# A change to a kernel

A Trainium2 kernel in raw Bass. Each change is traced through the code before it is run; then its result is given, and at the end why.

## The inputs

From the reference program:

~~~python
kernel_name = 'mk_seq_postln_d1_jaxref_r2_bc0283'
_drawn_inputs = setup_inputs
def setup_inputs(seed: int=0):
    np.random.seed(seed)
    _w = jnp.asarray
    def _L0_attn_setup():
        import jax, jax.numpy as jnp
        import numpy as np
        import math
        HIDDEN = 512
        N_HEADS = 16
        HEAD = HIDDEN // N_HEADS
        key = jax.random.key(seed)
        k1, k2, k3 = jax.random.split(key, 3)
        encodings = jax.random.normal(k1, (2, 1024, HIDDEN), dtype=jnp.float32)
        W_attn = jax.random.normal(k2, (HIDDEN, 3 * HIDDEN), dtype=jnp.float32) * 0.02
        b_attn = jnp.zeros((3 * HIDDEN,), dtype=jnp.float32)
        W_out = jax.random.normal(k3, (HIDDEN, HIDDEN), dtype=jnp.float32) * 0.02
        b_out = jnp.zeros((HIDDEN,), dtype=jnp.float32)
        return {'encodings': encodings, 'W_attn': W_attn, 'b_attn': b_attn, 'W_out': W_out, 'b_out': b_out}
    _L0_attn_in = _L0_attn_setup()
    def _L0_ffn_setup():
        import jax, jax.numpy as jnp
        import numpy as np
        CAPACITY_FACTOR = 0.5
        key = jax.random.key(seed)
        ks = jax.random.split(key, 5)
        B, S, D, F = (4, 2048, 512, 2048)
        scale_in = 1.0 / np.sqrt(D)
        scale_ff = 1.0 / np.sqrt(F)
        return {'hidden_states': jax.random.normal(ks[0], (B, S, D), dtype=jnp.float32), 'w_router': jax.random.normal(ks[1], (D,), dtype=jnp.float32) * scale_in, 'W1': jax.random.normal(ks[2], (D, F), dtype=jnp.float32) * scale_in, 'b1': jnp.zeros((F,), dtype=jnp.float32), 'W2': jax.random.normal(ks[3], (F, D), dtype=jnp.float32) * scale_ff, 'b2': jnp.zeros((D,), dtype=jnp.float32)}
    _L0_ffn_in = _L0_ffn_setup()
    _d = {'L0_attn_encodings': _L0_attn_in['encodings'], 'L0_attn_W_attn': _L0_attn_in['W_attn'], 'L0_attn_b_attn': _L0_attn_in['b_attn'], 'L0_attn_W_out': _L0_attn_in['W_out'], 'L0_attn_b_out': _L0_attn_in['b_out'], 'L0_ffn_w_router': _L0_ffn_in['w_router'], 'L0_ffn_W1': _L0_ffn_in['W1'], 'L0_ffn_b1': _L0_ffn_in['b1'], 'L0_ffn_W2': _L0_ffn_in['W2'], 'L0_ffn_b2': _L0_ffn_in['b2']}
    _x0 = _d['L0_attn_encodings']
    _d['L0_attn_encodings'] = jax.random.normal(jax.random.fold_in(jax.random.key(seed), 1), (8, 1024, 512), dtype=_x0.dtype)
    del _x0
    return _d
def setup_inputs(seed=0):
    import zlib
    import numpy as np
    out = dict(_drawn_inputs(seed))
    spreads = {'L0_attn_b_attn': (0.0, 0.1),
     'L0_attn_b_out': (0.0, 0.1),
     'L0_ffn_b1': (0.0, 0.513),
     'L0_ffn_b2': (0.0, 0.358)}
    factors = {'L0_attn_W_attn': 2.955}
    for name, (base, spread) in spreads.items():
        noise = np.random.default_rng([zlib.crc32(name.encode()), seed]).standard_normal(out[name].shape)
        drawn = base * np.exp(spread * noise) if base else spread * noise
        out[name] = jnp.asarray(drawn.astype(out[name].dtype))
    for name, factor in factors.items():
        out[name] = (out[name] * factor).astype(out[name].dtype)
    return out
~~~

## The kernel

This version passes the check below. Parts that the changes do not touch are left out, as marked.

~~~python
from contextlib import ExitStack
import concourse.bass as bass
from concourse import mybir
F32 = mybir.dt.float32
F32R = mybir.dt.float32r
BF16 = mybir.dt.bfloat16
U32 = mybir.dt.uint32
ALU = mybir.AluOpType
ACT = mybir.ActivationFunctionType
AX = mybir.AxisListType.X
P = 128
B = 8
N = 1024
D = 512
F = 2048
H = 16
HD = 32
HG = 4
KT = D // P
FT = F // P
TT = N // P
SCALE = float(HD) ** -0.5
NEG = -1.0e30
BIG = 3.0e38
EPS = 1e-5
U = 8 * B
BEATS = 16
A_AT = ((0.0, 8.5), (8.5, 30.0))
B_AT = ((28.0, 36.5), (36.5, 58.0))
F_LAG = (1.6, 1.6)
A_BANKS = (0, 1, 2)
B_BANKS = (3, 4)
PV_BANK = 5
D_BANKS = (6, 7)
UP_BANKS = (0, 1)
DOWN_BANK = 2
LAG = 2
FF_PE, FF_ACT, FF_DVE, FF_EVERY = 64 * 16 + 28, 64 * 16 + 31, 64 * 16 + 32, 4
def unit(u):
    return u // 8, u // 2 % 4, u % 2
def ksteps(u):
    return 4 * (u % 2 + 1)
def ksteps_before(u):
    return 12 * (u // 2) + 4 * (u % 2)
def tiles_before(u):
    return 4 * ksteps_before(u)
def chunks(u):
    c = u % 2
    some = [((h_,), qt, 0, 512, 0) for qt in range(4) for h_ in range(4)] if c else []
    last = [((0, 1, 2, 3), 0), ((0, 1), 1), ((2, 3), 1)] + [((h_,), qt) for qt in (2, 3) for h_ in range(4)]
    return some + [(hh, qt, 512 * c, P * (qt + 1), c) for hh, qt in last]
def added(u, k):
    return 10 * (u // 2) + 3 * (u % 2) + k - 1 if 1 <= k < ksteps(u) else None
def added_before(u):
    return 10 * (u // 2) + 3 * (u % 2)
def diag(u, k):
    i = k - 4 * (u % 2)
    return 4 * u + i if i >= 0 else None
def width(u, k):
    return 512 - max(0, k - 4 * (u % 2)) * P
def dense_jobs(slot):
    jobs = []
    i = slot // 2
    o = slot - 10
    out = [("O", o // 8, o % 8)] if 0 <= o < 8 * (B - 1) else []
    if slot % 2 == 0:
        if 0 <= slot < U:
            jobs += [("K", i, 1), ("V", i // 2, i % 2 * 2), ("V", i // 2, i % 2 * 2 + 1)]
    elif 0 <= slot + 1 < U:
        jobs += [("K", i + 1, 0), ("Q", slot + 1), ("Q", slot + 2)]
# ... lines 71 to 83 left out
PIECES = {"K": [1] * 12, "Q": [1] * 12, "V": [1] * 12, "O": [1] * 13, "T": [2], "S": [1], "N": [4], "C": [4] * 4}
TICKS = 54
FIRST_SLOT, LAST_SLOT = -2, U + 5
def earliest(job):
    if job[0] == "N":
        return 14 if job[1] % 2 else 10
    if job[0] == "O" and job[1] == B - 1:
        return (8, 0, 4, 8, 12, 0, 4, 8)[job[2]]
    if job[0] == "T":
        return 2 * job[1]
    if job[0] == "S":
        return 7 if job[1] == B - 1 else 0
    return 0
class Table:
    def __init__(self):
        self.number, self.beat, self.start, self.pieces, self.ended = {}, {}, {}, {}, {}
        self.order = []
        self.first, self.last = FIRST_SLOT * BEATS, LAST_SLOT * BEATS
        for slot in range(FIRST_SLOT, LAST_SLOT):
# ... lines 103 to 120 left out
        self.nat, self.packs, self.freed = {}, {}, {}
        for job in self.order:
# ... lines 123 to 141 left out
        for job in self.order:
# ... lines 143 to 163 left out
    def streams(self):
        self.tiles, self.formed, self.products = {}, {}, {}
        ring = []
        for u in range(U):
# ... lines 168 to 171 left out
                p = u // 2 * 2 * BEATS + at + (end - at) * sum(work[:j]) / sum(work)
                ring.append((p, ("A", u, j, x)))
            ring.append((u // 2 * 2 * BEATS + end + F_LAG[u % 2], ("F", u)))
            at, end = B_AT[u % 2]
            work = [168 + 0.87 * width(u, t // 4) for t in range(4 * ksteps(u))]
            for t in range(4 * ksteps(u)):
                p = u // 2 * 2 * BEATS + at + (end - at) * sum(work[:t]) / sum(work)
# ... lines 179 to 193 left out
    def vector_in(self, n):
        now = self.ended.get(n, [])
        return [j for j in self.ended.get(n - 1, []) if j[0] in "KQT"] + [
            j for j in self.ended.get(n - 2, []) if j[0] == "N"] + [j for j in now if j[0] in "OCS"]
    def x_half(self, job):
        if job[0] == "K":
            return job[1] // 4, job[2]
        if job[0] == "Q":
            return job[1] // 8, job[1] % 2
        return job[1] // 2, job[2] // 2
    def ring_in(self, n):
        return [(j, x) for p, j, x in self.ring.get(n, ())]
    def score_tiles(self, n):
        return [x for p, x in self.tiles.get(n, ())]
    def steps_formed(self, n):
        return [x[:2] for x in self.score_tiles(n) if x[2] == 3]
    def pv_steps(self, n):
        return self.products.get(n, [])
def count_ranks(e, s, cs, score, srow, cmpb, t):
    rk = cs["rk"]
# ... lines 214 to 227 left out
    p, rk, rku, lst, sg = b % 2, cs["rk"], cs["rku"], cs["lst"], cs["sg"]
# ... lines 229 to 238 left out
def store_ranks(e, s, cs, b, t, lD):
    p = b % 2
    if t == 0:
        e.wait_ge(s["rank_list"], b + 1)
    e.indirect_dma_start(lD[:, :], bass.IndirectOffsetOnAxis(ap=cs["rku"][:, p, t:t + 1], axis=0),
                         cs["lst"][:, p, t, :], None).then_inc(s["lst", p], 16)
def ff_steps(first, n):
    i, rest = divmod(n - first, FF_EVERY)
    return [i] if n >= first and rest == 0 else []
def ff_later(first, last):
    done = -(-(last - first) // FF_EVERY)
    assert 11 <= done < FT
    return [(b, i) for b in range(B) for i in range(FT + LAG) if b or i >= done]
def layer(nc, s, args, dr, cs, out):
    T = Table()
    x, xt, wqkv, wo, bat, b_out, w_router, W1, b1, W2, b2 = args
    with ExitStack() as st:
        def sb(name, shape, dt):
            return st.enter_context(nc.sbuf_tensor(name, shape, dt))
        with ExitStack() as ff:
            def over(name, shape, dt):
                return ff.enter_context(nc.sbuf_tensor(name, shape, dt))
            def weight(name):
                return over(name, [P, F], F32R)
# ... lines 263 to 276 left out
            G = over("G", [P, 2, 512], F32)
        with ExitStack() as ff:
            def place(name, size):
                ff.enter_context(nc.sbuf_tensor(name, [P, size], F32))
            def raw(name):
                return ff.enter_context(nc.sbuf_tensor(name, [P, F], F32))
            place("r0", 4 * 1024)
            Wo_raw = raw("Wo_raw")
            Wk_raw = ff.enter_context(nc.sbuf_tensor("Wk_raw", [P, 1024], F32))
            Wv_raw = ff.enter_context(nc.sbuf_tensor("Wv_raw", [P, 1024], F32))
            x_raw = ff.enter_context(nc.sbuf_tensor("x_raw", [P, KT, N], F32))
# ... lines 288 to 296 left out
            srow0 = ff.enter_context(nc.sbuf_tensor("srow0", [P, N], F32))
            cmpb0 = ff.enter_context(nc.sbuf_tensor("cmpb0", [P, N], BF16))
        with ExitStack() as ff:
            ff.enter_context(nc.sbuf_tensor("r6", [P, 6 * 1024], F32))
            W1r0, W1r1, W1r2 = [ff.enter_context(nc.sbuf_tensor(f"W1r{k}", [P, F], F32)) for k in range(3)]
# ... lines 302 to 309 left out
        xT = (sb("xTh", [P, KT, N], F32R), xTl)
        CB = sb("CB", [P, D], F32R)
        Qp = sb("Qp", [98, 4, 4, 512], F32R)
        Kp = sb("Kp", [98, 4, 4, 512], F32R)
        V = sb("V", [P, 6, 2, 256], F32)
        acc = sb("Pa", [P, 2, HG, 512], F32)
        P3 = sb("P3", [P, HG, 512], F32)
        nat = sb("nat", [P, 3, 2, 512], F32R)
# ... lines 318 to 320 left out
        xb = sb("xb", [P, 2, D], F32)
# ... lines 322 to 325 left out
        ones = sb("ones", [P, P], F32R)
# ... lines 327 to 332 left out
        li = sb("li", [P, 2, 4, 2], U32)
        b1c = sb("b1c", [P, FT], F32)
        st2, mv2, rs2 = sb("st2", [P, 4, 6], F32), sb("mv2", [P, 4, 2], F32), sb("rs2", [P, 4, 1], F32)
        hg = (hg0, hg1)
# ... lines 337 to 344 left out
        PS = st.enter_context(nc.psum_tensor("PS", [P, 8, 512], F32))
        PO = PS[:, PV_BANK, :]
# ... lines 347 to 352 left out
        def bank(job):
            return PS[:, D_BANKS[T.number[job] % 2], :]
        def done(job):
            return s["d_mm"], T.number[job] + 1
        def freed(job):
            name, value = T.freed[job]
            return s[name], value
        def packed(job):
            return s["nat", T.nat[job] % 3], 48 * (T.nat[job] // 3 + 1)
        def steps_done(u):
            return s["pv"], ksteps_before(u + 1)
        def tiles_read(u, k):
            return s["b_mm"], tiles_before(u) + 4 * k
        def formed(u, k):
            return s["b_exp"], tiles_before(u) + 4 * k + 4
        last_x = max(T.x_users[B - 1, c] for c in range(2))
        last_o = T.number["O", B - 1, TT - 1]
        def summed(u):
            return done(("N", u))
        def o_number(job):
            return job[1] * TT + job[2]
        def probs(u, k):
            if k == 0:
                return acc[:, u % 2, :, :]
            a = added(u, k) % 3
            return Pm[:, a, :, :] if a < 2 else P3[:, :, :]
        Wkf = [w.rearrange("p j k n -> p (j k n)") for w in Wk]
        Wvf = [w.rearrange("p k n -> p (k n)") for w in Wv]
        load_w = {T.beat["K", i - 1, 1] + 1: i for i in range(1, 4 * B)}
        load_v = {T.beat["V", q - 1, 3] + 1: q for q in range(1, 2 * B)}
        load_x = {BEATS * 8 * b - (21 if c else 30): (b, c) for b in range(1, B) for c in range(2)}
        load_x[T.first] = (0, 1)
        w_first, v_first = -6, -9
        o_beat, o_conv, o_load, t_load = T.o_beat, T.o_conv, T.o_load, T.t_load
        o_store = {}
        for u in range(U):
# ... lines 389 to 403 left out
        def sync(e):
            def ff_load(c):
                if c < 4:
                    e.dma_start(ff_raw[c][:, :], W1[c * P:c * P + P, :]).then_inc(s["rw", c], 16)
                else:
                    e.dma_start(ff_raw[c][:, :].rearrange("p (k n) -> p k n", k=4), W2[c - 4]).then_inc(s["rw", c], 16)
            def load_scores(b):
                e.wait_ge(s["rank_list"], b)
                e.wait_ge(s["scd"], 16 * (b + 1))
                e.dma_start(srow7[:, :], scD[b].rearrange("(a n) -> a n", a=1).broadcast_to([P, N])
                            ).then_inc(s["srow7"], 16)
            def load_list(b):
                e.wait_ge(s["lst", b % 2], 16 * TT * (b // 2 + 1))
                if b >= 2:
                    for t in range(4):
                        e.wait_ge(s["fo", t], 16 * (b - 1))
                e.dma_start(li[:, b % 2, :, :], lD[b, 0]).then_inc(s["li", b % 2], 16)
            def x_half(b, c):
                if b:
                    e.wait_ge(s["d_mm"], T.x_users[b - 1, c] + 1)
                e.dma_start(x_raw[:, :, c * 512:c * 512 + 512], xt[b, c]).then_inc(s["xraw", c], 16)
            def w_raw(i):
                e.dma_start(Wk_raw[:, :], wqkv[i]).then_inc(s["w_in"], 16)
            def v_raw(q):
                e.dma_start(Wv_raw[:, :], wqkv[4 + q]).then_inc(s["v_in"], 16)
            def store(item, parts, sem):
                for k in range(2):
                    e.dma_start(wD[item, :, 1024 * k:1024 * k + 1024], parts[k].bitcast(F32)).then_inc(sem, 16)
            def load(item, parts, sem):
                for k in range(2):
                    e.dma_start(parts[k].bitcast(F32), wD[item, :, 1024 * k:1024 * k + 1024]).then_inc(sem, 16)
            x_half(0, 0)
            w_raw(0)
            e.dma_start(cs["battn"][:], bat).then_inc(s["bias"], 16)
            x_half(0, 1)
            v_raw(0)
            e.wait_ge(s["ones"], 4)
            for n in range(T.first, T.last):
                if n == w_first:
                    e.wait_ge(s["w_split"], 1)
                    store(0, Wkf, s["w_st"])
                if n == w_first + 1:
                    e.dma_start(Wo_raw[:, :], wo).then_inc(s["wo_in"], 16)
                    e.dma_start(wrB[:], w_router.rearrange("(a n) -> a n", a=1).broadcast_to([P, D])
                                ).then_inc(s["rows"], 16)
                    e.dma_start(crow, b_out.rearrange("(a n) -> a n", a=1)).then_inc(s["rows"], 16)
                if n == v_first + 2:
                    e.wait_ge(s["v_split"], 1)
                    store(4, Wvf, s["v_st"])
                if n in load_x and n > T.first:
                    x_half(*load_x[n])
                if n in load_w:
                    i = load_w[n]
                    e.wait_ge(*done(("K", i - 1, 1)))
                    e.wait_ge(s["w_st"], 32 * min(i, 4))
                    if i < 4:
                        w_raw(i)
                    else:
                        load(i % 4, Wkf, s["w_in"])
                if n in load_v:
                    q = load_v[n]
                    e.wait_ge(*done(("V", q - 1, 3)))
                    e.wait_ge(s["v_st"], 32 * min(q, 2))
                    if q < 2:
                        v_raw(q)
                    else:
                        load(4 + q % 2, Wvf, s["v_in"])
                if n - 7 in load_w and load_w[n - 7] < 4:
                    i = load_w[n - 7]
                    e.wait_ge(s["w_split"], i + 1)
                    store(i, Wkf, s["w_st"])
                if n - 7 in load_v and load_v[n - 7] < 2:
                    q = load_v[n - 7]
                    e.wait_ge(s["v_split"], q + 1)
                    store(4 + q, Wvf, s["v_st"])
                for a, x_ in T.ring_in(n - 1):
# ... lines 480 to 560 left out
        def gpsimd(e):
            e.memset(cs["identf"][:], 0.0).then_inc(s["c0"], 1)
            e.memset(maskA[:], 0.0).then_inc(s["c0"], 1)
            e.memset(cs["half"][:], -0.5).then_inc(s["c0"], 1)
            e.memset(cs["ltri"][:], 1.0).then_inc(s["c0"], 1)
            e.memset(cs["minus"][:], -1.0).then_inc(s["c0"], 1)
            e.wait_ge(s["c0"], 5)
            e.affine_select(out=cs["identf"][:], in_=cs["identf"][:], compare_op=ALU.not_equal, fill=1.0, base=0,
                            pattern=[[-1, P]], channel_multiplier=1).then_inc(s["c0"], 1)
            m = maskA[:, 512 - P:512]
            e.affine_select(out=m, in_=m, compare_op=ALU.is_ge, fill=NEG, base=0,
                            pattern=[[-1, P]], channel_multiplier=1).then_inc(s["c0"], 1)
            e.affine_select(out=cs["ltri"][:], in_=cs["ltri"][:], compare_op=ALU.is_gt, fill=0.0, base=0,
                            pattern=[[-1, P]], channel_multiplier=1).then_inc(s["c0"], 1)
            e.iota(cs["tok"][:], pattern=[[P, TT]], base=0, channel_multiplier=1).then_inc(s["c0"], 1)
            links = 0
            def gather(b):
                e.wait_ge(s["li", b % 2], 16 * (b // 2 + 1))
                if b == 1:
                    e.wait_ge(*summed(U - 1))
                if b >= 2:
                    e.wait_ge(s["f2"], 4 * (b - 1))
                for t in range(4):
                    e.indirect_dma_start(hg[b % 2][:, t, :], None, hD[0:b * N + N, :],
                                         bass.IndirectOffsetOnAxis(ap=li[:, b % 2, t, 0:1], axis=0)
                                         ).then_inc(s["hg", b % 2], 16)
            for n in range(T.first, T.last):
                for u, k in T.steps_formed(n):
# ... lines 589 to 637 left out
            for b in range(B):
# ... lines 639 to 648 left out
                for t in range(4):
                    e.wait_ge(s["f3"], 4 * b + t + 1)
                    e.indirect_dma_start(outf, bass.IndirectOffsetOnAxis(ap=li[:, b % 2, t, 0:1], axis=0), ys[t],
                                         None).then_inc(s["fo", t], 16)
            for t in range(4):
                e.wait_ge(s["fo", t], 16 * B)
        def scalar(e):
            e.preload_act_table_set("natural_log_exp_and_others")
            def split_w(i):
                e.wait_ge(s["w_in"], 16 * (i + 1))
                for j in range(2):
                    o = 512 * j
                    e.activation(Wkf[0][:, o:o + 512], Wk_raw[:, o:o + 512], ACT.Copy,
                                 scale=1.0 if j else SCALE).then_inc(s["w_hi"], 1)
            def split_v(q):
                e.wait_ge(s["v_in"], 16 * (q + 1))
                e.activation(Wvf[0], Wv_raw[:, :], ACT.Copy).then_inc(s["v_hi"], 1)
            def split_x(b, c, half):
                e.wait_ge(s["xraw", c], 16 * (b + 1))
                k, o = 2 * half, c * 512
                e.activation(xT[0][:, k:k + 2, o:o + 512], x_raw[:, k:k + 2, o:o + 512],
                             ACT.Copy).then_inc(s["x_hi"], 1)
            def ff_split(c, a, z):
                e.wait_ge(s["rw", c], 16)
                e.activation(ff_hi[c][:, a:z], ff_raw[c][:, a:z], ACT.Copy).then_inc(s["whi2"], 1)
            def turn(b, t):
                e.wait_ge(s["ht"], 4 * (b - 1) + t + 1)
                e.wait_ge(s["up"], FT * b)
                e.activation(hT[:, 0, :, t * P:t * P + P], PS[:, D_BANKS[t % 2], :].rearrange("p (k n) -> p k n", k=KT),
                             ACT.Copy).then_inc(s["hthi"], 1)
            def ff_step(b, i):
                if i < FT:
                    j = b * FT + i
                    e.wait_ge(s["up"], j + 1)
                    if j == 0:
                        e.wait_ge(s["fc"], 16)
                    if j >= 2:
                        e.wait_ge(s["glo"], j - 1)
                    e.activation(G[:, j % 2, :], PS[:, UP_BANKS[j % 2], :], ACT.Gelu_apprx_tanh,
                                 bias=b1c[:, i:i + 1]).then_inc(s["gelu"], 1)
                if b == 0 and i in w2_step:
                    ff_split(w2_step[i], 0, F)
                if i == FT - 1 and b + 1 < B:
                    for t in range(4):
                        turn(b + 1, t)
            split_x(0, 0, 0)
            split_x(0, 0, 1)
            split_w(0)
            for n in range(T.first, T.last):
                if n == v_first:
                    split_v(0)
# ... lines 700 to 791 left out
        def vector(e):
            links = [0]
            def link(ins):
                links[0] += 1
                ins.then_inc(s["v_link"], 1)
            def linked():
                e.wait_ge(s["v_link"], links[0])
# ... lines 799 to 816 left out
            def shift_out(j, u):
                src = PS[0:16, A_BANKS[j % 3], 0:P]
                e.wait_ge(s["a_mm"], j + 1)
                if u:
                    e.wait_ge(s["shift"], 32 * u)
                link(e.tensor_copy(shs[:, 0, :], src))
                linked()
                e.tensor_tensor(shs[:, 1, :], src, shs[:, 0, :].bitcast(F32), ALU.subtract).then_inc(s["a_max"], 1)
            def scores_out(j, b):
                e.wait_ge(s["a_mm"], j + 1)
                if b:
                    e.wait_ge(s["scd"], 16 * b)
                e.tensor_copy(sct[:, :], PS[0:TT, A_BANKS[j % 3], 0:P]).then_inc(s["a_max"], 1)
            def ring_entry(j, x_):
                if x_[0] == "F":
                    shift_out(j, x_[1])
                elif x_[0] == "S":
                    scores_out(j, x_[1])
                else:
                    max_piece(j, *x_[1:])
            def evacuate(job):
# ... lines 838 to 857 left out
                elif job[0] == "N":
# ... lines 859 to 862 left out
                    e.wait_ge(s["o_cp"], u + 1)
                    e.tensor_tensor(part, src, part, ALU.mult).then_inc(s["ev_v"], 1)
                elif job[0] == "C":
                    e.wait_ge(*done(job))
# ... lines 867 to 870 left out
                    linked()
                    e.tensor_tensor(CB[96:97, :], crow, CB[0:1, :].bitcast(F32), ALU.subtract).then_inc(s["ev_v"], 1)
                else:
                    o = o_number(job)
                    y = xb[:, o % 2, :]
                    e.wait_ge(*done(job))
                    e.wait_ge(s["xb", o % 2], 16 * (o // 2 + 1))
                    e.tensor_tensor(y, src, y, ALU.add).then_inc(s["ev_v"], 1)
                    e.wait_ge(*freed(job))
                    link(e.bn_stats(lst_[:, o % 2, :], y))
            def split_w(i):
                for j in range(2):
                    o = 512 * j
                    e.wait_ge(s["w_hi"], 2 * i + j + 1)
                    ins = e.scalar_tensor_tensor(out=Wkf[1][:, o:o + 512], in0=Wk_raw[:, o:o + 512],
                                                 scalar=1.0 if j else SCALE, in1=Wkf[0][:, o:o + 512].bitcast(F32),
                                                 op0=ALU.mult, op1=ALU.subtract)
                ins.then_inc(s["w_split"], 1)
            def split_v(q):
                e.wait_ge(s["v_hi"], q + 1)
                e.tensor_tensor(Wvf[1], Wv_raw[:, :], Wvf[0].bitcast(F32), ALU.subtract).then_inc(s["v_split"], 1)
            def split_x(b, c, k):
                o = c * 512
                e.wait_ge(s["x_hi"], 2 * (2 * b + c) + k // 2 + 1)
                e.tensor_tensor(xT[1][:, k, o:o + 512], x_raw[:, k, o:o + 512],
                                xT[0][:, k, o:o + 512].bitcast(F32), ALU.subtract).then_inc(s["x_lo"], 1)
            def ff_split(c, a, z, number):
                e.wait_ge(s["whi2"], number)
                e.tensor_tensor(ff_lo[c][:, a:z], ff_raw[c][:, a:z], ff_hi[c][:, a:z].bitcast(F32),
                                ALU.subtract).then_inc(s["wlo2"], 1)
            def turn(b, t):
                e.wait_ge(s["hthi"], 4 * (b - 1) + t + 1)
                dst = hT[:, 0, :, t * P:t * P + P]
                e.tensor_tensor(hT[:, 1, :, t * P:t * P + P], PS[:, D_BANKS[t % 2], :].rearrange("p (k n) -> p k n", k=KT),
                                dst.bitcast(F32), ALU.subtract).then_inc(s["htlo"], 1)
            def take(b):
                if b == 0:
                    e.wait_ge(s["fc"], 32)
                for t in range(4):
                    e.wait_ge(s["dn"], 4 * (FT * b + FT - 1) + t + 1)
                    if b:
                        e.wait_ge(s["fo", t], 16 * b)
                    e.tensor_tensor(ys[t], PS[:, DOWN_BANK + t, :], b2B[:], ALU.add).then_inc(s["f1"], 1)
            def add_up(b):
                for t in range(4):
                    e.wait_ge(s["f1"], 4 * b + t + 1)
                    e.scalar_tensor_tensor(out=ys[t], in0=ys[t], scalar=li[:, b % 2, t, 1:2].bitcast(F32),
                                           in1=hg[b % 2][:, t, :], op0=ALU.mult, op1=ALU.add).then_inc(s["f2"], 1)
            def measure(b):
                for t in range(4):
                    e.wait_ge(s["f2"], 4 * b + t + 1)
                    e.bn_stats(st2[:, t, :], ys[t]).then_inc(s["fst"], 1)
                for t in range(4):
                    e.wait_ge(s["fst"], 4 * b + t + 1)
                    e.bn_aggr(mv2[:, t, :], st2[:, t, :]).then_inc(s["fmv"], 1)
            def normalise(b):
                for t in range(4):
                    e.wait_ge(s["frs"], 4 * b + t + 1)
                    e.tensor_scalar(ys[t], ys[t], mv2[:, t, 0:1], rs2[:, t, 0:1], ALU.subtract,
                                    ALU.mult).then_inc(s["f3"], 1)
            def ff_step(b, i):
                if i < FT:
                    j = b * FT + i
                    e.wait_ge(s["gelu"], j + 1)
                    if j == 0:
                        e.wait_ge(*summed(U - 1))
                    if j >= 3:
                        e.wait_ge(s["dn"], 4 * (j - 2))
                    e.tensor_copy(Gs[:, j % 3, 0, :], G[:, j % 2, :]).then_inc(s["ghi"], 1)
                    e.wait_ge(s["ghi"], j + 1)
                    e.tensor_tensor(Gs[:, j % 3, 1, :], G[:, j % 2, :], Gs[:, j % 3, 0, :].bitcast(F32),
                                    ALU.subtract).then_inc(s["glo"], 1)
                if b == 0 and i in w2_step:
                    c = w2_step[i]
                    ff_split(c, 0, F, 8 + c - 3)
                if i == FT - 1 and b + 1 < B:
                    for t in range(4):
                        turn(b + 1, t)
                if b + 1 < B:
                    r = i if b else i - 3
                    if r == 0:
                        e.wait_ge(s["srow7"], 16 * (b + 1))
                    if 0 <= r < TT:
                        count_ranks(e, s, cs, sc[:, b + 1, :], srow7, cmpb7, r)
                    elif r == TT:
                        list_ranks(e, s, cs, b + 1)
                if i == FT + LAG - 1:
                    take(b)
                if b and i < 3:
                    (add_up, measure, normalise)[i](b - 1)
            e.memset(CB[:, :].bitcast(F32), 0.0).then_inc(s["ones"], 1)
            e.memset(ones[:, :].bitcast(F32), 1.0).then_inc(s["ones"], 1)
            e.memset(cs["rk"][:, 0, 0:1], 0.0).then_inc(s["ones"], 1)
            e.memset(Kp[96:98, :, :, :].bitcast(F32), 1.0).then_inc(s["ones"], 1)
            for k in range(KT):
                split_x(0, 0, k)
            split_w(0)
            e.wait_ge(s["bias"], 16)
            e.tensor_scalar(bA[:, 0:4], bA[:, 0:4], SCALE, None, ALU.mult).then_inc(s["b_scaled"], 1)
            e.wait_ge(s["c0"], 9)
            for n in range(T.first, T.last):
                some = T.ring_in(n)
                todo = T.vector_in(n)
                if n == v_first:
                    split_v(0)
# ... lines 976 to 981 left out
                for j in o_conv.get(n - 1, ()):
# ... lines 983 to 985 left out
                    e.tensor_tensor(Os[:, 1, :, :], Ot[:, :, :], Os[:, 0, :, :].bitcast(F32),
                                    ALU.subtract).then_inc(s["os"], 1)
                for j in o_beat.get(n - 1, ()):
                    o = o_number(j)
# ... lines 990 to 1015 left out
                if n in (2 * BEATS + 6, 2 * BEATS + 7):
# ... lines 1017 to 1019 left out
                    e.tensor_tensor(Wo[1][:, k:k + 2, :], Wo_rawk[:, k:k + 2, :], Wo[0][:, k:k + 2, :].bitcast(F32),
                                    ALU.subtract).then_inc(s["wo_lo"], 1)
                if n in w1_lo:
                    c, h_ = w1_lo[n]
# ... lines 1024 to 1030 left out
        def tensor(e):
            def wait_ready(job):
                kind, d = job[0], T.number[job]
                if kind in "KQV":
                    b, c = T.x_half(job)
                    e.wait_ge(s["x_lo"], KT * (2 * b + c + 1))
                    name, r, split = ("v", job[1], 2) if kind == "V" else ("w", job[1] if kind == "K" else job[1] // 2, 4)
                    if r < split:
                        e.wait_ge(s[name + "_split"], r + 1)
                    else:
                        e.wait_ge(s[name + "_in"], 16 * split + 32 * (r + 1 - split))
                elif kind == "N":
                    u = job[1]
                    e.wait_ge(s["padd"], 2 * added_before(u + 1))
                elif kind == "C":
                    e.wait_ge(s["wo_in"], 16)
                    e.wait_ge(s["bias"], 16)
                elif kind == "T":
                    e.wait_ge(s["hg", 0], 64)
                elif kind == "S":
                    e.wait_ge(s["score"], TT * (job[1] + 1))
                else:
                    e.wait_ge(s["os"], o_number(job) + 1)
                    if o_number(job) == 0:
                        e.wait_ge(s["wo_lo"], 2)
                        e.wait_ge(*freed(("C",)))
                if d >= 2:
                    e.wait_ge(*freed(T.order[d - 2]))
            def dense(job, k):
# ... lines 1060 to 1062 left out
                if kind in "KQ":
                    term, kt = divmod(k, KT)
                    wh, xh = ((0, 0), (1, 0), (0, 1))[term]
                    c = job[2] if kind == "K" else job[1] % 2
                    ins = e.matmul(to, Wk[wh][:, 1 if kind == "K" else 0, kt, :], xT[xh][:, kt, c * 512:c * 512 + 512],
                                   start=k == 0, stop=k == 11)
                elif kind == "V":
                    for n_ in (2 * k, 2 * k + 1):
# ... lines 1071 to 1114 left out
            def transpose_maxima(j, u):
                e.wait_ge(s["a_max"], T.ring_no["A", u, len(chunks(u)) - 1] + 1)
                e.wait_ge(s["a_max"], j - 2)
                e.transpose(PS[0:16, A_BANKS[j % 3], 0:P], nm[:, u % 2, u % 2, :, :].rearrange("p h t -> p (h t)"),
                            cs["identf"][:]).then_inc(s["a_mm"], 1)
            def transpose_scores(j, b):
                e.wait_ge(s["score"], TT * (b + 1))
                e.wait_ge(s["a_max"], j - 2)
                e.transpose(PS[0:TT, A_BANKS[j % 3], 0:P], sc[:, b, :], cs["identf"][:]).then_inc(s["a_mm"], 1)
            def ring_entry(j, x_):
                if x_[0] == "F":
                    transpose_maxima(j, x_[1])
                elif x_[0] == "S":
                    transpose_scores(j, x_[1])
                else:
                    a_piece(j, *x_[1:])
            def b_tile(u, k, h_):
                i, c = u // 2, u % 2
                j = tiles_before(u) + 4 * k + h_
                w = width(u, k)
                if k == 0 and h_ == 0:
                    e.wait_ge(s["shift"], 32 * (u + 1))
                if j >= 2:
                    e.wait_ge(s["b_exp"], j - 1)
                e.matmul(PS[:, B_BANKS[j % 2], 0:w], Kp[0:98, (2 * i + k // 4) % 4, h_, k % 4 * P:k % 4 * P + P],
                         Qp[0:98, u % 4, h_, 512 - w:512], start=True, stop=True).then_inc(s["b_mm"], 1)
# ... lines 1141 to 1156 left out
            def turn(b, t):
                e.wait_ge(s["hg", b % 2], 64 * (b // 2 + 1))
                i = 4 * (b - 1) + t
                if i < 2:
                    e.wait_ge(*freed(T.order[-1 - i]))
                else:
                    e.wait_ge(s["htlo"], i - 1)
                for k in range(KT):
                    ins = e.transpose(PS[:, D_BANKS[t % 2], k * P:k * P + P], hg[b % 2][:, t, k * P:k * P + P],
                                      cs["identf"][:])
                ins.then_inc(s["ht"], 1)
# ... lines 1168 to 1182 left out
            def down(b, f):
                j = b * FT + f
                e.wait_ge(s["glo"], j + 1)
                if j == 0:
                    e.wait_ge(s["b_exp"], tiles_before(U))
                    e.wait_ge(s["o_cp"], U)
                if b == 0 and f % 4 == 0:
                    e.wait_ge(s["wlo2"], 9 + f // 4)
                for t in range(4):
                    if f == 0 and b:
                        e.wait_ge(s["f1"], 4 * (b - 1) + t + 1)
                    for n_, (gh, wh) in enumerate(((0, 0), (1, 0), (0, 1))):
                        ins = e.matmul(PS[:, DOWN_BANK + t, :], Gs[:, j % 3, gh, t * P:t * P + P],
                                       W2p[wh][f // 4][:, f % 4, :], start=f == 0 and n_ == 0,
                                       stop=f == FT - 1 and n_ == 2)
                    ins.then_inc(s["dn"], 1)
            def ff_step(b, i):
                if i < FT:
                    up(b, i)
                if FT - 1 <= i <= FT and b + 1 < B:
                    for t in range(2):
                        turn(b + 1, 2 * (i - FT + 1) + t)
                if i >= LAG:
                    down(b, i - LAG)
            e.wait_ge(s["ones"], 4)
            for n in range(T.first, T.last):
                for i in ff_steps(FF_PE, n):
                    ff_step(0, i)
                pieces = [x_ for x_ in T.pieces[n] if x_[0][0] != "N"]
                todo = [(p - n, 0, (j, x_)) for p, j, x_ in T.ring.get(n, ())]
# ... lines 1213 to 1223 left out
            block.scalar(scalar)
            block.vector(vector)
            block.tensor(tensor)
SEMAPHORES = ("c0", "bias", "b_scaled", "w_in", "w_hi", "w_split", "w_st", "v_in", "v_hi", "v_split", "v_st", "wo_in",
              "wo_hi", "wo_lo", "x_hi", "x_lo", "ones", "rows", "d_mm", "ev_v", "ev_a", "kq_hi", "a_mm", "a_max",
              "shift", "b_mm", "b_exp", "keep", "padd", "pv", "o_cp", "nln", "rinv", "ot", "os_hi", "os",
              "lmva", "rs", "hset", "oset", "score", "sge", "sig", "scd", "srow", "srow7", "rank_list", "v_link", "v_rank", "p_link",
              "wlo2", "whi2", "fc", "f1", "f2", "f3", "fmv", "fst", "frs", "f_link", "ht", "t_hi", "hthi", "htlo", "up", "gelu",
              "ghi", "glo", "dn")
SLOTTED = {"xraw": 2, "of_st": 2, "nat": 3, "ost": 2, "hst": 2, "xb": 2, "lst": 2, "rw": 8, "li": 2, "hg": 2, "fo": 4}
def program(nc, x, xt, wqkv, wo, bat, b_out, w_router, W1, b1, W2, b2, out):
    dr = {
        "wqkv": nc.dram_tensor("wqkv_s", [6, P, 2048], F32).ap(),
        "h": nc.dram_tensor("h_s", [B * N, D], F32).ap(),
        "list": nc.dram_tensor("list_s", [B * N, 2], U32).ap(),
        "sc": nc.dram_tensor("sc_s", [B, N], F32).ap(),
        "o": nc.dram_tensor("o_s", [B, P, KT, N], F32).ap(),
    }
    with ExitStack() as ctx:
        s = {name: ctx.enter_context(nc.semaphore("s_" + name)) for name in SEMAPHORES}
        for name, n in SLOTTED.items():
            for k in range(n):
                s[name, k] = ctx.enter_context(nc.semaphore(f"s_{name}_{k}"))
        def sb(name, shape, dt):
            return ctx.enter_context(nc.sbuf_tensor(name, shape, dt))
        cs = {
            "identf": sb("identf", [P, P], F32),
            "ltri": sb("ltri", [P, P], BF16), "tok": sb("tok", [P, TT], U32), "battn": sb("battn", [P, 12], F32),
            "half": sb("half", [P, 2], F32), "minus": sb("minus", [P, TT], F32),
            "sc": sb("sc", [P, B, TT], F32), "sg": sb("sg", [P, B, TT], F32),
            "rk": sb("rk", [P, 3, TT], F32), "rku": sb("rku", [P, 2, TT], U32), "lst": sb("lst", [P, 2, TT, 2], U32),
            "rank_n": 0,
        }
        layer(nc, s, (x, xt, wqkv, wo, bat, b_out, w_router, W1, b1, W2, b2), dr, cs, out)
def kernel(**inputs):
# ... lines 1259 to 1275 left out
    for name, a in laid:
        a = np.ascontiguousarray(a)
        arrays[f"in_{name}"] = a
        args.append(nc.dram_tensor(f"in_{name}", a.shape, mb.dt.from_np(a.dtype), kind="ExternalInput").ap())
    args.append(nc.dram_tensor("out_0", (8, 1024, 512), mb.dt.float32, kind="ExternalOutput").ap())
# ... lines 1281 to 1284 left out
~~~

## The check

Each version is built for the chip and then run in the instruction-level simulator with its race detector on. The run must end, and the outputs must be finite and agree with the reference within bounds. A version can fail by a data race, a semaphore race, a deadlock, NaN or inf, wrong values, a read of memory that it has not written, or a refusal by the build. The simulator fills memory that was never written with NaN and refuses most reads of bytes that still belong to an earlier tile.

## Change 1, to the kernel above

~~~diff
--- before.py
+++ after.py
@@ -63,8 +63,10 @@
     i = slot // 2
     o = slot - 10
     out = [("O", o // 8, o % 8)] if 0 <= o < 8 * (B - 1) else []
-    if slot % 2 == 0:
-        if 0 <= slot < U:
+    if slot == -1:
+        jobs += [("Q", 0), ("K", 0, 0), ("V", 0, 0), ("V", 0, 1), ("Q", 1), ("K", 0, 1)]
+    elif slot % 2 == 0:
+        if 0 < slot < U:
             jobs += [("K", i, 1), ("V", i // 2, i % 2 * 2), ("V", i // 2, i % 2 * 2 + 1)]
     elif 0 <= slot + 1 < U:
         jobs += [("K", i + 1, 0), ("Q", slot + 1), ("Q", slot + 2)]
@@ -367,6 +369,8 @@
             return s["b_exp"], tiles_before(u) + 4 * k + 4
         last_x = max(T.x_users[B - 1, c] for c in range(2))
         last_o = T.number["O", B - 1, TT - 1]
+        def x_high(b, c, k):
+            return (s["x_hi"], 2 * (2 * b + c - 1) + k // 2 + 1) if b or c else (s["x0_hi"], k + 1)
         def summed(u):
             return done(("N", u))
         def o_number(job):
@@ -381,8 +385,8 @@
         load_w = {T.beat["K", i - 1, 1] + 1: i for i in range(1, 4 * B)}
         load_v = {T.beat["V", q - 1, 3] + 1: q for q in range(1, 2 * B)}
         load_x = {BEATS * 8 * b - (21 if c else 30): (b, c) for b in range(1, B) for c in range(2)}
-        load_x[T.first] = (0, 1)
-        w_first, v_first = -6, -9
+        load_x[-15] = (0, 1)
+        w_first, v_first, wo_at = T.beat["K", 0, 0] + 4, -13, 8
         o_beat, o_conv, o_load, t_load = T.o_beat, T.o_conv, T.o_load, T.t_load
         o_store = {}
         for u in range(U):
@@ -423,7 +427,10 @@
                     e.wait_ge(s["d_mm"], T.x_users[b - 1, c] + 1)
                 e.dma_start(x_raw[:, :, c * 512:c * 512 + 512], xt[b, c]).then_inc(s["xraw", c], 16)
             def w_raw(i):
-                e.dma_start(Wk_raw[:, :], wqkv[i]).then_inc(s["w_in"], 16)
+                if i == 0:
+                    e.dma_start(Wk_raw[:, 512:1024], wqkv[0, :, 512:1024]).then_inc(s["w_in"], 16)
+                else:
+                    e.dma_start(Wk_raw[:, :], wqkv[i]).then_inc(s["w_in"], 16)
             def v_raw(q):
                 e.dma_start(Wv_raw[:, :], wqkv[4 + q]).then_inc(s["v_in"], 16)
             def store(item, parts, sem):
@@ -432,25 +439,26 @@
             def load(item, parts, sem):
                 for k in range(2):
                     e.dma_start(parts[k].bitcast(F32), wD[item, :, 1024 * k:1024 * k + 1024]).then_inc(sem, 16)
-            x_half(0, 0)
+            e.dma_start(Wk_raw[:, 0:512], wqkv[0, :, 0:512]).then_inc(s["wq_in"], 16)
+            for k in range(KT):
+                e.dma_start(x_raw[:, k, 0:512], xt[0, 0, :, k, :]).then_inc(s["x0", k], 16)
             w_raw(0)
             e.dma_start(cs["battn"][:], bat).then_inc(s["bias"], 16)
+            v_raw(0)
             x_half(0, 1)
-            v_raw(0)
-            e.wait_ge(s["ones"], 4)
             for n in range(T.first, T.last):
                 if n == w_first:
-                    e.wait_ge(s["w_split"], 1)
+                    e.wait_ge(s["w_split"], 2)
                     store(0, Wkf, s["w_st"])
-                if n == w_first + 1:
+                if n == wo_at:
                     e.dma_start(Wo_raw[:, :], wo).then_inc(s["wo_in"], 16)
                     e.dma_start(wrB[:], w_router.rearrange("(a n) -> a n", a=1).broadcast_to([P, D])
                                 ).then_inc(s["rows"], 16)
                     e.dma_start(crow, b_out.rearrange("(a n) -> a n", a=1)).then_inc(s["rows"], 16)
-                if n == v_first + 2:
+                if n == wo_at + 2:
                     e.wait_ge(s["v_split"], 1)
                     store(4, Wvf, s["v_st"])
-                if n in load_x and n > T.first:
+                if n in load_x and load_x[n][0] > 0:
                     x_half(*load_x[n])
                 if n in load_w:
                     i = load_w[n]
@@ -470,7 +478,7 @@
                         load(4 + q % 2, Wvf, s["v_in"])
                 if n - 7 in load_w and load_w[n - 7] < 4:
                     i = load_w[n - 7]
-                    e.wait_ge(s["w_split"], i + 1)
+                    e.wait_ge(s["w_split"], 2 * i + 2)
                     store(i, Wkf, s["w_st"])
                 if n - 7 in load_v and load_v[n - 7] < 2:
                     q = load_v[n - 7]
@@ -573,6 +581,10 @@
             e.affine_select(out=cs["ltri"][:], in_=cs["ltri"][:], compare_op=ALU.is_gt, fill=0.0, base=0,
                             pattern=[[-1, P]], channel_multiplier=1).then_inc(s["c0"], 1)
             e.iota(cs["tok"][:], pattern=[[P, TT]], base=0, channel_multiplier=1).then_inc(s["c0"], 1)
+            e.memset(CB[:, :].bitcast(F32), 0.0).then_inc(s["ones"], 1)
+            e.memset(ones[:, :].bitcast(F32), 1.0).then_inc(s["ones"], 1)
+            e.memset(cs["rk"][:, 0, 0:1], 0.0).then_inc(s["ones"], 1)
+            e.memset(Kp[96:98, :, :, :].bitcast(F32), 1.0).then_inc(s["ones"], 1)
             links = 0
             def gather(b):
                 e.wait_ge(s["li", b % 2], 16 * (b // 2 + 1))
@@ -654,17 +666,20 @@
                 e.wait_ge(s["fo", t], 16 * B)
         def scalar(e):
             e.preload_act_table_set("natural_log_exp_and_others")
-            def split_w(i):
-                e.wait_ge(s["w_in"], 16 * (i + 1))
-                for j in range(2):
+            def split_w(i, parts=(0, 1)):
+                for j in parts:
                     o = 512 * j
+                    if i == 0 and j == 0:
+                        e.wait_ge(s["wq_in"], 16)
+                    else:
+                        e.wait_ge(s["w_in"], 16 * (i + 1))
                     e.activation(Wkf[0][:, o:o + 512], Wk_raw[:, o:o + 512], ACT.Copy,
                                  scale=1.0 if j else SCALE).then_inc(s["w_hi"], 1)
             def split_v(q):
                 e.wait_ge(s["v_in"], 16 * (q + 1))
                 e.activation(Wvf[0], Wv_raw[:, :], ACT.Copy).then_inc(s["v_hi"], 1)
             def split_x(b, c, half):
-                e.wait_ge(s["xraw", c], 16 * (b + 1))
+                e.wait_ge(s["xraw", c], 16 * (b + c))
                 k, o = 2 * half, c * 512
                 e.activation(xT[0][:, k:k + 2, o:o + 512], x_raw[:, k:k + 2, o:o + 512],
                              ACT.Copy).then_inc(s["x_hi"], 1)
@@ -691,9 +706,11 @@
                 if i == FT - 1 and b + 1 < B:
                     for t in range(4):
                         turn(b + 1, t)
-            split_x(0, 0, 0)
-            split_x(0, 0, 1)
-            split_w(0)
+            split_w(0, (0,))
+            for k in range(KT):
+                e.wait_ge(s["x0", k], 16)
+                e.activation(xT[0][:, k, 0:512], x_raw[:, k, 0:512], ACT.Copy).then_inc(s["x0_hi"], 1)
+            split_w(0, (1,))
             for n in range(T.first, T.last):
                 if n == v_first:
                     split_v(0)
@@ -878,20 +895,19 @@
                     e.tensor_tensor(y, src, y, ALU.add).then_inc(s["ev_v"], 1)
                     e.wait_ge(*freed(job))
                     link(e.bn_stats(lst_[:, o % 2, :], y))
-            def split_w(i):
-                for j in range(2):
+            def split_w(i, parts=(0, 1)):
+                for j in parts:
                     o = 512 * j
                     e.wait_ge(s["w_hi"], 2 * i + j + 1)
-                    ins = e.scalar_tensor_tensor(out=Wkf[1][:, o:o + 512], in0=Wk_raw[:, o:o + 512],
-                                                 scalar=1.0 if j else SCALE, in1=Wkf[0][:, o:o + 512].bitcast(F32),
-                                                 op0=ALU.mult, op1=ALU.subtract)
-                ins.then_inc(s["w_split"], 1)
+                    e.scalar_tensor_tensor(out=Wkf[1][:, o:o + 512], in0=Wk_raw[:, o:o + 512],
+                                           scalar=1.0 if j else SCALE, in1=Wkf[0][:, o:o + 512].bitcast(F32),
+                                           op0=ALU.mult, op1=ALU.subtract).then_inc(s["w_split"], 1)
             def split_v(q):
                 e.wait_ge(s["v_hi"], q + 1)
                 e.tensor_tensor(Wvf[1], Wv_raw[:, :], Wvf[0].bitcast(F32), ALU.subtract).then_inc(s["v_split"], 1)
             def split_x(b, c, k):
                 o = c * 512
-                e.wait_ge(s["x_hi"], 2 * (2 * b + c) + k // 2 + 1)
+                e.wait_ge(*x_high(b, c, k))
                 e.tensor_tensor(xT[1][:, k, o:o + 512], x_raw[:, k, o:o + 512],
                                 xT[0][:, k, o:o + 512].bitcast(F32), ALU.subtract).then_inc(s["x_lo"], 1)
             def ff_split(c, a, z, number):
@@ -958,17 +974,16 @@
                     take(b)
                 if b and i < 3:
                     (add_up, measure, normalise)[i](b - 1)
-            e.memset(CB[:, :].bitcast(F32), 0.0).then_inc(s["ones"], 1)
-            e.memset(ones[:, :].bitcast(F32), 1.0).then_inc(s["ones"], 1)
-            e.memset(cs["rk"][:, 0, 0:1], 0.0).then_inc(s["ones"], 1)
-            e.memset(Kp[96:98, :, :, :].bitcast(F32), 1.0).then_inc(s["ones"], 1)
+            split_w(0, (0,))
             for k in range(KT):
                 split_x(0, 0, k)
-            split_w(0)
+            split_w(0, (1,))
             e.wait_ge(s["bias"], 16)
             e.tensor_scalar(bA[:, 0:4], bA[:, 0:4], SCALE, None, ALU.mult).then_inc(s["b_scaled"], 1)
-            e.wait_ge(s["c0"], 9)
             for n in range(T.first, T.last):
+                if n == 0:
+                    e.wait_ge(s["c0"], 9)
+                    e.wait_ge(s["ones"], 4)
                 some = T.ring_in(n)
                 todo = T.vector_in(n)
                 if n == v_first:
@@ -1031,12 +1046,14 @@
         def tensor(e):
             def wait_ready(job):
                 kind, d = job[0], T.number[job]
-                if kind in "KQV":
+                if job == ("Q", 0):
+                    e.wait_ge(s["w_hi"], 1)
+                elif kind in "KQV":
                     b, c = T.x_half(job)
                     e.wait_ge(s["x_lo"], KT * (2 * b + c + 1))
                     name, r, split = ("v", job[1], 2) if kind == "V" else ("w", job[1] if kind == "K" else job[1] // 2, 4)
                     if r < split:
-                        e.wait_ge(s[name + "_split"], r + 1)
+                        e.wait_ge(s[name + "_split"], r + 1 if kind == "V" else 2 * r + 2)
                     else:
                         e.wait_ge(s[name + "_in"], 16 * split + 32 * (r + 1 - split))
                 elif kind == "N":
@@ -1064,6 +1081,13 @@
                     term, kt = divmod(k, KT)
                     wh, xh = ((0, 0), (1, 0), (0, 1))[term]
                     c = job[2] if kind == "K" else job[1] % 2
+                    if job == ("Q", 0):
+                        if term == 0:
+                            e.wait_ge(*x_high(0, 0, kt))
+                        elif term == 2:
+                            e.wait_ge(s["x_lo"], kt + 1)
+                        elif kt == 0:
+                            e.wait_ge(s["w_split"], 1)
                     ins = e.matmul(to, Wk[wh][:, 1 if kind == "K" else 0, kt, :], xT[xh][:, kt, c * 512:c * 512 + 512],
                                    start=k == 0, stop=k == 11)
                 elif kind == "V":
@@ -1204,8 +1228,9 @@
                         turn(b + 1, 2 * (i - FT + 1) + t)
                 if i >= LAG:
                     down(b, i - LAG)
-            e.wait_ge(s["ones"], 4)
             for n in range(T.first, T.last):
+                if n == 0:
+                    e.wait_ge(s["ones"], 4)
                 for i in ff_steps(FF_PE, n):
                     ff_step(0, i)
                 pieces = [x_ for x_ in T.pieces[n] if x_[0][0] != "N"]
@@ -1224,13 +1249,13 @@
             block.scalar(scalar)
             block.vector(vector)
             block.tensor(tensor)
-SEMAPHORES = ("c0", "bias", "b_scaled", "w_in", "w_hi", "w_split", "w_st", "v_in", "v_hi", "v_split", "v_st", "wo_in",
+SEMAPHORES = ("c0", "bias", "b_scaled", "wq_in", "x0_hi", "w_in", "w_hi", "w_split", "w_st", "v_in", "v_hi", "v_split", "v_st", "wo_in",
               "wo_hi", "wo_lo", "x_hi", "x_lo", "ones", "rows", "d_mm", "ev_v", "ev_a", "kq_hi", "a_mm", "a_max",
               "shift", "b_mm", "b_exp", "keep", "padd", "pv", "o_cp", "nln", "rinv", "ot", "os_hi", "os",
               "lmva", "rs", "hset", "oset", "score", "sge", "sig", "scd", "srow", "srow7", "rank_list", "v_link", "v_rank", "p_link",
               "wlo2", "whi2", "fc", "f1", "f2", "f3", "fmv", "fst", "frs", "f_link", "ht", "t_hi", "hthi", "htlo", "up", "gelu",
               "ghi", "glo", "dn")
-SLOTTED = {"xraw": 2, "of_st": 2, "nat": 3, "ost": 2, "hst": 2, "xb": 2, "lst": 2, "rw": 8, "li": 2, "hg": 2, "fo": 4}
+SLOTTED = {"xraw": 2, "of_st": 2, "nat": 3, "ost": 2, "hst": 2, "xb": 2, "lst": 2, "x0": 4, "rw": 8, "li": 2, "hg": 2, "fo": 4}
 def program(nc, x, xt, wqkv, wo, bat, b_out, w_router, W1, b1, W2, b2, out):
     dr = {
         "wqkv": nc.dram_tensor("wqkv_s", [6, P, 2048], F32).ap(),
~~~

### Trace

1. The hunks, in order.
- `dense_jobs`: slot -1 takes Q0, K(0,0), V(0,0), V(0,1), Q1, K(0,1); slot 0 loses its K and V jobs.
- `x_high`: new helper; `x0_hi` for (0,0), `x_hi` shifted down by 2 otherwise.
- `load_x[-15]`, `w_first`, `v_first = -13`, `wo_at = 8`: beats move.
- sync `w_raw(0)`: only columns 512:1024 of `Wk_raw`, on `w_in`.
- sync prologue: `Wk_raw[:, 0:512]` on `wq_in`, four `x_raw` DMAs on `x0,k`; `e.wait_ge(s["ones"], 4)` removed; `Wo_raw`, `wrB`, `crow` loads at `wo_at`; `store(4, ...)` at `wo_at + 2`; `w_split` counts doubled.
- gpsimd: gains the four memsets (`CB`, `ones`, `rk`, `Kp[96:98]`) on `ones`.
- scalar: `split_w` by parts, `xraw` wait `16 * (b + c)`, per-k copies on `x0_hi`.
- vector: `w_split` once per half, `x_high` wait, memsets removed, `c0` and `ones` waits moved to `n == 0`.
- tensor: fine-grained waits for ("Q", 0), `2 * r + 2`, `ones` wait at `n == 0`.
- New semaphores `wq_in`, `x0_hi`, `x0` (4 slots).

2. Job set. Before, slot -1 (i = -1) gave K(0,0), Q0, Q1 and slot 0 gave K(0,1), V(0,0), V(0,1). The new slot -1 lists the same six, and `0 < slot` drops slot 0's copy. The `out` list is empty there, since o < 0. Beats run from `T.first` = -32, slot -1 covers -16..-1, and six jobs of 12 pieces exceed `TICKS = 54`. The placing in `__init__` is left out.

3. `xraw` counts. Half c = 0 of batch 0 no longer increments `xraw,0`, so batch b reaches 16b: b = 1 waits 16, b = 7 waits 112. For c = 1, `x_half(0, 1)` still counts: 16(b+1), and `16 * (b + c)` gives 16 for b = 0 and 128 for b = 7. `load_x[n][0] > 0` stops a second (0,1) load at beat -15. Each `x0,k` has one DMA, waited at its full 16. The counts agree.

4. `x_hi` counts. Scalar `split_x` now starts at (0,1), so its halves give 1 and 2. `x_high(0,1,0)` = 2·0+0+1 = 1, `x_high(0,1,3)` = 2, `x_high(1,0,0)` = 3, `x_high(7,1,3)` = 28+2 = 30, which is 15 halves × 2. `x_lo` still gains 4 per half in the old order, so `KT * (2 * b + c + 1)` stands.

5. Weight counts. `w_in` takes 16 for i = 0 (K half) and 16 each for i = 1..3, so the tensor formula `16 * split + 32 * (r + 1 - split)` = 96 at r = 4 is unchanged. `w_hi` goes 1, 2 for j = 0, 1, matching `2 * i + j + 1`. `w_split` now rises by 2 per i, and every printed wait was doubled: sync 2 and `2 * i + 2`, tensor `2 * r + 2`. Waits in the hidden parts of scalar and vector are left out.

6. Q0's waits. Term 0 reads `Wk[0][:, 0]` after `w_hi >= 1` and `xT[0][:, kt]` after `x0_hi >= kt + 1`. Term 1 reads `Wk[1][:, 0]` after `w_split >= 1`. Term 2 reads `xT[1][:, kt]` after `x_lo >= kt + 1`. With d = 0 no `freed` wait is lost. Columns 0:512 of `Wkf` are j = 0 under "p j k n -> p (j k n)", the half scaled by `SCALE`, which Q reads. K(0,0) then waits `x_lo >= 4` and `w_split >= 2`. Every operand has its writer before it.

7. Deadlock from the later `store(4, Wvf, s["v_st"])` at beat 10? `load_v[1]` sits at `T.beat["V", 0, 3] + 1`, and V(0,3) belongs to slot 2 (i = 1), beat 32 or later unless scheduled ahead. Its wait `v_st >= 32` is therefore met by a store issued earlier on sync. The K store at `T.beat["K",0,0] + 4` should precede `load_w[1]` at `T.beat["K",0,1] + 1`; three jobs lie between K(0,0) and K(0,1), and in the same beat the `w_first` block comes first. Scalar's `split_x(0,1)` is keyed on `load_x[-15]` in hidden lines, and Q1 is fifth in order. No cycle shows in the printed lines.

8. The memsets on GpSimd. All four targets are SBUF, and `Kp[96:98]` starts at partition 96; memset is a listed GpSimd operation. They write bytes disjoint from `identf`, `maskA`, `ltri` and `tok`. Growth is six semaphores on about 95.

9. The removed sync wait. The passing sync ran `e.wait_ge(s["ones"], 4)` before its loop. What did it order? At `w_first + 1` sync issues `e.dma_start(crow, b_out...)`. Vector later runs `e.tensor_tensor(CB[96:97, :], crow, CB[0:1, :].bitcast(F32), ALU.subtract)`. The definition of `crow` is left out. `CB` is cleared whole by `e.memset(CB[:, :].bitcast(F32), 0.0)`. Whether the wait was there for some sync DMA into memset bytes, such as `crow`, depends on lines that are left out.

10. Does sync still learn of `ones` before beat 8? Among its printed waits by then are `w_split >= 2`, raised by the vector prologue before `n == 0`, and at `load_w[1]` the waits `done(("K", 0, 1))` and `w_st`. Tensor waits on `ones` only `if n == 0`. K(0,1) is the last of six jobs, 72 pieces against `TICKS = 54`; if it spilled past beat 0, its `d_mm` increment follows tensor's `ones` wait and so carries it to sync, provided `load_w[1]` falls before beat 8. `T.beat` of K(0,1) is formed in hidden lines. A link before `wo_at = 8` is plausible and not established.

11. Vector before beat 0. It evacuates Q0 and K(0,0) (`T.vector_in`, kinds "KQT") at negative beats without `c0` or `ones`. Those write `nat`, which no memset touches. `bA` is read after `bias`. Tensor's negative-beat jobs read only `Wk`, `Wv` and `xT`. Score tiles reading `Kp[0:98]` start at `B_AT` 28 and ring entries at `A_AT` 0.0, both at or after the `n == 0` waits. The packing DMAs into `Kp` rows below 96 do not meet rows 96:98.

12. The C job. Tensor waits `wo_in >= 16` and vector reads `crow` after hidden waits; moving the load from beat -5 to 8 matters only if a waiter blocks what sync needs before beat 8. The beat of ("C",) lies in the left-out part of `dense_jobs`; the `Wo` split sits at beats 38 and 39, well after 8.

13. Weighing. Every changed count adds up for first, middle and last trips, and no fault is certain from the printed lines. The open risk is the dropped `ones` wait on sync against the GpSimd memset of `CB`, a possible race that depends on hidden lines, with a schedule deadlock second. The riskiest new access is Q0's early matmuls, closed by `e.wait_ge(*x_high(0, 0, kt))`, `e.wait_ge(s["x_lo"], kt + 1)` and `e.wait_ge(s["w_split"], 1)`. The forecast is a pass, with a data race the likeliest alternative.

Verdict before the run: it passes the check (chance of passing: 57 in 100).

### Result

The version failed with a data race.

~~~text
RaceCondition: Serialization hazard (Pool instruction with Q7 core 6 writing SBUF partitions 96-111 then Pool instruction with Q7 core 0 writing SBUF partitions 96-111): the earlier instruction is Pool instruction #17 and engine Pool is only synchronized with Pool instructions through #9 when the current instruction issues; two Q7 cores both reading, or both writing, the same 16 SBUF partitions at the same time can corrupt data and hang the Pool engine (seen on trn2 hardware). Make the Pool engine wait for the earlier instruction's completion before it issues the current one.
Earlier instruction:
I-1931 :  PL Memset out=[dt.float32@rk_set:[[24, 128], [1, 1]]] mode=Const constant=0  update:S[s_ones]++1
Current instruction:
I-1932 :  PL Memset out=[dt.float32@Kp_set+786432:[[8192, 2], [1, 8192]]] mode=Const constant=1065353216  update:S[s_ones]++1
~~~

## Trying a fix

The earlier instruction, Pool #17, is the memset of `cs["rk"][:, 0, 0:1]` over 128 partitions, so core 6 writes partitions 96-111. The current one is the memset of `Kp[96:98]`. Cores are counted from its start partition 96, so core 0 serves that block. Pool is synchronized only through #9: its last printed wait is `c0 >= 5`, and the change appended four memsets with no wait between them. The added `Kp` memset line set the fault off; on Vector it used no Q7 cores. Pool must see every earlier full-height instruction complete first: `c0 >= 9` covers the selects and iota, `ones >= 3` the three memsets. Moving the `Kp` memset first would still leave such neighbours. The next Pool instruction may meet the same clash in reverse, so `ones >= 4` follows.

~~~diff
--- before.py
+++ after.py
@@ -585,5 +585,8 @@
             e.memset(ones[:, :].bitcast(F32), 1.0).then_inc(s["ones"], 1)
             e.memset(cs["rk"][:, 0, 0:1], 0.0).then_inc(s["ones"], 1)
+            e.wait_ge(s["c0"], 9)
+            e.wait_ge(s["ones"], 3)
             e.memset(Kp[96:98, :, :, :].bitcast(F32), 1.0).then_inc(s["ones"], 1)
+            e.wait_ge(s["ones"], 4)
             links = 0
             def gather(b):
~~~

The counts can be met: nine earlier `c0` increments, three `ones` increments, then the fourth from `Kp`, all on Pool before its loop. No deadlock arises, and Vector, Tensor and sync keep their counts. The Pool waits order core 0 after core 6 and the reverse. The remaining risk is the dropped `ones` wait on sync: if `crow` lies in `CB`, its load at beat 8 may race with the memset. Its ordering rests on left-out lines, so a pass is likelier but not certain. Chance of passing: 76 in 100.

The patched version passed the check.

The pass confirms that the Pool waits close the reported pair; the patched version was not run on a chip. This cures the fault and keeps the change, giving up overlap between these memsets and whatever follows on Pool. `c0 >= 9` likely adds nothing: each core runs in order, so `ones >= 3` implies it. The closing `ones >= 4` guards left-out lines, was a guess, and was not tested alone.

## Why change 1 failed

The deciding rule comes from the message: two Q7 cores must not both read, or both write, the same 16 partitions at once, disjoint bytes or not. The Trainium skill, GPSIMD Engine Reference, states that consecutive Pool instructions are no barrier between cores. In the passing kernel the four memsets ran on Vector, which has no Q7 cores. The message reports corruption and hangs on trn2; a chip was not run.

The trace in hindsight. Step 8 stopped too early. Its sentence "They write bytes disjoint from `identf`, `maskA`, `ltri` and `tok`" is true, but disjoint bytes do not make back-to-back Pool instructions safe, and it never set the four memsets against each other. It noted "`Kp[96:98]` starts at partition 96" and stopped short of asking which core serves those partitions.

Step 13's "no fault is certain from the printed lines" was false: both memsets are printed, with no wait between them. It ranked the dropped sync wait `e.wait_ge(s["ones"], 4)`, followed up in steps 9 and 10, as the main risk. The patched version does not restore it, and the check found no race there. Step 8's semaphore count was loose: the passing code has 69 + 31 = 100, the change 106. Step 1 says that Vector's `c0` and `ones` waits moved to `n == 0`; only the `c0` wait moved, and Vector's `ones` wait is new.

To carry over. When instructions move onto GpSimd, compare the start partition and range of each with its Pool neighbours, not only the bytes. Where different cores, counted from each operand's start partition, would both read or both write the same 16 partitions, the later instruction needs a Pool wait that proves the earlier one complete, or an explicit drain, before it. A start at partition 96 behind full-height writes is one such case.
